# A change to a kernel

A Trainium2 kernel in raw Bass. Each change is traced through the code before it is run; then its result is given, and at the end why.

## The inputs

From the reference program:

~~~python
kernel_name = 'mk_seq_preln_d1_jaxref_r4_938cf9'
~~~

The reference program's inputs, by name, type and shape:

~~~text
L0_attn_hidden_states: float32 [8, 512, 512]
L0_attn_wq_a: float32 [384, 512]
L0_attn_q_norm_w: float32 [384]
L0_attn_wq_b: float32 [3072, 384]
L0_attn_wkv_a: float32 [192, 512]
L0_attn_kv_norm_w: float32 [128]
L0_attn_wkv_b: float32 [4096, 128]
L0_attn_wo: float32 [512, 2048]
L0_ffn_gate_w: float32 [512, 1536]
L0_ffn_up_w: float32 [512, 1536]
L0_ffn_down_w: float32 [1536, 512]
L0_ffn_gate_scale: float32 [1536]
L0_ffn_up_scale: float32 [1536]
L0_ffn_down_scale: float32 [512]
~~~

## The kernel

This version passes the check below. Parts that the changes do not touch are left out, as marked.

~~~python
from contextlib import ExitStack
import concourse.bass as bass
import numpy as np
from concourse import mybir
F32 = mybir.dt.float32
F16 = mybir.dt.float16
F8 = mybir.dt.float8e4
I32 = mybir.dt.int32
U16 = mybir.dt.uint16
ALU = mybir.AluOpType
ACT = mybir.ActivationFunctionType
AX_X = mybir.AxisListType.X
P = 128
B, S, H = 8, 512, 512
NH = 16
# ... lines 16 to 19 left out
NT = S // P
NK = H // P
# ... lines 22 to 24 left out
EPS_LN = 1e-5
# ... lines 26 to 43 left out
N_VO_SETUP = 2
def chunk_of(i):
    return i - 1 if 1 <= i <= NC_HEADS else None
def ffn_chunk(c):
    if c == 0:
        return NC_HEADS
# ... lines 50 to 56 stand in the diff
HB = H // 2
N_BLK = 7
W_B11, W_B21, W_T1, W_T2, W_T3, W_T4, W_B22 = range(N_BLK)
N_EARLY = 4
X_E1, X_O1, X_O2, X_S3, X_S1, X_S2, X_S4 = range(N_BLK)
EARLY = [(X_E1, W_B11, 0, True), (X_O1, W_B21, 2, True), (X_S1, W_T1, 1, True), (X_S2, W_T2, 0, False)]
# ... lines 63 to 70 left out
RSQRT_OPS = 9
RMS_N = RSQRT_OPS
def build(nc, x, w_a, w_pe, w_nope, w_k, w_v, w_o, norm_cols, kv_norm_row, w_ffn,
          gate_scale, up_scale, down_scale, ident_d, cos_d, sin_d, out):
    ctx = ExitStack()
    with ctx:
        def sb(name, shape, dt):
            return ctx.enter_context(nc.sbuf_tensor(name, shape, dt))
        def sem(name):
            return ctx.enter_context(nc.semaphore(name))
# ... lines 81 to 83 left out
        WVO = sb("WVO", [P, NH, 2, H], F16)
# ... lines 85 to 93 left out
        bn = sb("bn", [P, NT, 6], F32)
        mv = sb("mv", [P, NT, 2], F32)
# ... lines 96 to 98 left out
        rs_t = sb("rs_t", [P, 8], F32)
# ... lines 100 to 108 left out
        row_sum = sb("row_sum", [P, NT], F32)
        row_sq = sb("row_sq", [P, NT], F32)
        ARENA_B = 109056
        arena = sb("arena", [P, ARENA_B // 4], F32)
        def carve(at, dt, *shape):
            size = {F32: 4, F16: 2, F8: 1, U16: 2}[dt]
            n = int(np.prod(shape))
            assert at % 4 == 0 and n * size % 4 == 0 and at + n * size <= ARENA_B, (at, shape)
# ... lines 117 to 133 left out
        XN2 = carve(o_pbuf, F32, NT, H)
        TH = carve(o_pbuf, F32, 2, S)
        GT = carve(o_pbuf + 4096, F32, 2, S)
        YT = carve(o_pbuf, F32, NT, H)
        FT = carve(o_pbuf + 8192, F32, 2, S)
        FU = carve(o_pbuf + 12288, F16, 4, 2, S)
        DSC = carve(o_pbuf + 20480, F32, H)
        o_misc = take(6656)
        CT = carve(o_misc + 4608, F16, 2, S)
# ... lines 143 to 175 left out
        XR = carve(o_xr, F32, NT, H)
        XN = carve(o_xn, F32, NT, H)
        XT1 = carve(o_xn, F16, 2, NT, NK, P)
        STG = carve(o_xt, F16, 2, NT, H)
        STG_FIRST = WFF[:, 3 * NK * FF - 2 * NT * H:].rearrange("p (a t h) -> p a t h", a=2, t=NT)
        assert at[0] <= ARENA_B, at[0]
# ... lines 182 to 187 left out
        assert 8 * n_blk == 2 * N_DUO * 2 * H
# ... lines 189 to 198 left out
        o_gk = (3 * NK * FF - 2 * NT * H) // 2
        g_k = wff32[:, o_gk:o_gk + NH * KL].rearrange("p (h n) -> p h n", h=NH)
        g_kn = carve(o_qpe + 1024 + 4 * NH * KL, F32, KL)
        o_gv = (3 * NK * FF - 2 * NT * H) // 2 - NH * KL
# ... lines 203 to 206 left out
        f_b16 = [carve(o_misc + 2 * FC * i, F16, FC) for i in range(2)]
        f_clip = carve(o_misc + 4 * FC, F16, FC)
        def f_set(c):
            return c % 2 + (2 if c >= NC_HEADS else 0)
        bank = [ctx.enter_context(nc.psum_tensor(f"bank{i}", [P, 512], F32)) for i in range(4, 8)]
        SC = ctx.enter_context(nc.psum_tensor("scores", [P, 4, 512], F32))
# ... lines 213 to 218 stand in the diff
        SETUP_KBANK = (BQ, BT, BC, BO)
        KBANK = (SC[:, 0], SC[:, 1], SC[:, 3], BO)
        QBANK = (BQ, BQ, SC[:, 2], BT)
        VBANK_LAST = (BQ, BC)
        VBANK_LATE = (BQ, SC[:, 2])
        DBANK = (BO, BT, BC)
        def order_of_duo(b, j):
            return b * (NH * NT) + 8 * j + (NT if j == N_DUO - 1 else 0)
        def order_of_head(b, h):
            return b * (NH * NT) + (8 * (N_DUO - 1) if h == NH - 2 else (NH - 1) * NT)
# ... lines 229 to 240 left out
        def any_bank(n):
            return SC[:, n, :] if n < 4 else bank[n - 4][:, :]
        s = {n: sem(n) for n in (
# ... lines 244 to 246 left out
            "ln_chain", "set_chain", "rms_chain", "k_chain",
# ... lines 248 to 250 left out
            "lat", "qap", "qah", "qal", "mxr", "shift",
            "sp", "ex", "ph", "pl", "den", "rden", "ctp", "cth", "ctl", "outp", "outr",
            "gu", "th", "gt", "ft", "fh", "fl", "dn", "yt", "yo", "yv",
            "sq", "t_plain", "t_sum", "t_hi", "t_lo", "t_out", "dsn", "rdn", "nm", "nm3", "x_hi", "x_sum", "x_lo", "w_early", "w_late",
# ... lines 255 to 262 left out
        class Chain:
            def __init__(self, eng, name, base):
                self.eng, self.sem, self.base, self.n = eng, s[name], base, 0
            def add(self, ins):
                self.n += 1
                ins.then_inc(self.sem, 1)
            def wait(self):
                self.eng.wait_ge(self.sem, self.base + self.n)
            def link(self, ins):
                self.add(ins)
                self.wait()
        def tile(t):
            return slice(t * P, (t + 1) * P)
        def mul3(pe, dst, ls, rs, first, last):
            pe.matmul(dst, lhsT=ls(0), rhs=rs(0), start=first, stop=False)
            pe.matmul(dst, lhsT=ls(0), rhs=rs(1), start=False, stop=False)
            return pe.matmul(dst, lhsT=ls(1), rhs=rs(0), start=False, stop=last)
        def latent_banks(setup):
            q = [BO] + [SC[:, t] for t in range(1, NT)] if setup else list(QBANK)
            return {"q": q, "k": list(SETUP_KBANK) if setup else list(KBANK)}
        def latents_order(setup):
            return [(w, t) for w in "qk" for t in range(NT)] if setup else LATENTS
        def GBANK(c):
            return BO if c == 1 else BQ
        def UBANK(c):
            return BT if c == 1 else BC
# ... lines 289 to 309 left out
        def ab_step(m):
            hq, j = m // NQ, m % NQ
            dst = (BQ, BC, BT)[m][:, :] if m < N_AB_FIRST else SC[:, m % 3, :]
# ... lines 313 to 315 left out
        def vo_step(h):
            return (BC if h == 0 else BO if h == NH - 1 else BT)[:, :], lambda p: WVO[:, h, p, :], ncol[:, NQ:NQ + 1]
        @block.sync
        def _(sp):
# ... lines 320 to 346 left out
            def prob_rows_hi(g, par, half):
                two = slice(2 * half, 2 * half + 2)
                sp.wait_ge(s["ph"], NT * g + 2 * half + 2)
# ... lines 350 to 352 left out
            def prob_rows_lo(g, par, half):
                two = slice(2 * half, 2 * half + 2)
                sp.wait_ge(s["pl"], 2 * g + half + 1)
# ... lines 356 to 416 left out
            def query_rows(a, half):
                two = slice(2 * half, 2 * half + 2)
                for p, made in enumerate(("qsh", "qsl")):
                    sp.wait_ge(s[made], a * NT + 2 * half + 2)
# ... lines 421 to 442 left out
            def early_blocks(b, j):
                if j == 0:
                    sp.wait_ge(s["t_out"], 16 * N_DUO)
                    sp.wait_ge(s["outp"], b * (NH * NT))
                else:
                    sp.wait_ge(s["outp"], order_of_duo(b, j - 1) + N_EARLY)
                sp.dma_start(WB[:, :, 0:N_EARLY], w_duo[j, :, :, 0:N_EARLY]).then_inc(s["w_early"], 16)
            def late_blocks(b, j):
                if j > 0:
                    sp.wait_ge(s["outp"], order_of_duo(b, j - 1) + 8)
                sp.dma_start(WB[:, :, N_EARLY:], w_duo[j, :, :, N_EARLY:]).then_inc(s["w_late"], 16)
            def batch(b, last, first=False, plain=False, ahead=True):
                base = b * NH
                stg = STG_FIRST if first else STG
                for i in range(NH):
# ... lines 458 to 475 left out
                    if i == (0 if plain else 1) and not first:
                        sp.wait_ge(s["stored"], b * (16 * NT))
                        sp.dma_start(XR, xb[bass.ds(b, 1)].rearrange("a p t d -> (a p) t d")).then_inc(s["ld_res"], 16)
# ... lines 479 to 492 left out
                sp.dma_start(DSC, down_scale.rearrange("(a d) -> a d", a=1).broadcast_to((P, H))).then_inc(s["ld_dsc"], 16)
# ... lines 494 to 516 left out
                for t in range(NT):
# ... lines 518 to 521 left out
                    sp.dma_start(ob[bass.ds(b, 1), :, t].rearrange("a p d -> (a p) d"), XR[:, t]).then_inc(s["stored"], 16)
# ... lines 523 to 533 left out
            sp.dma_start(XR, x[0].rearrange("(t p) d -> p t d", p=P)).then_inc(s["ld_res"], 16)
# ... lines 535 to 549 left out
        def _(pe):
            def absorbed_weights(m):
# ... lines 552 to 554 left out
                if m < N_AB_FIRST:
                    pe.wait_ge(s["lat"], NT + (1, 3, 3)[m])
                elif m < 2 * N_AB_FIRST:
                    pe.wait_ge(s["lat"], m % 3 + 1)
# ... lines 559 to 568 left out
            def output_weights(h):
                if h == 0:
                    pe.wait_ge(s["ld_v"], 16)
                if h == NH - 1:
                    pe.wait_ge(s["outr"], (h - 2) * NT)
                elif h > 1:
                    pe.wait_ge(s["outr"], (h - 2) * NT + 2)
# ... lines 576 to 583 left out
            def latent(which, t, setup=False):
                xt = (lambda p, k: XT[:, p, k, tile(t)]) if setup else (lambda p, k: XT1[:, p, t, k, :])
                c0, c1 = (0, QL) if which == "q" else (QL, NA)
                dst = latent_banks(setup)[which][t][:, 0:c1 - c0]
                for k in range(NK):
                    m = mul3(pe, dst, lambda p: xt(p, k), lambda p: WA[:, p, k, c0:c1], k == 0, k == NK - 1)
                m.then_inc(s["qkv"], 1)
# ... lines 591 to 603 left out
            def setup_latents():
# ... lines 605 to 609 left out
                for t in range(NT):
                    if t == NT - 1:
                        pe.wait_ge(s["lat"], 1)
# ... lines 613 to 647 left out
            def absorb(h, g):
# ... lines 649 to 654 left out
                for j in range(NQ):
                    m = mul3(pe, BQ[:, :], lambda p: w(p, j), lambda p: QT[:, p, :, j, :], j == 0, j == NQ - 1)
                m.then_inc(s["qap"], 1)
            def scores(b, pair, par):
# ... lines 659 to 661 left out
                for t in range(NT):
                    if b >= B_PLAIN and 0 < pair * 2 + par < NH - 1:
                        pe.wait_ge(s["ex"], g * NT + (t - NT + 1))
                    elif not (isinstance(pair, int) and pair == 0 and par == 0):
                        pe.wait_ge(s["ph"], g * NT + (t - NT + 1))
                    elif isinstance(b, int) and b == 0:
# ... lines 668 to 671 left out
                    pe.matmul(SC[:, t, :], lhsT=Q1[rows, par, tile(t)], rhs=KB[rows, :], start=True, stop=False)
                for t in range(NT):
                    dst = SC[:, t, :]
                    pe.matmul(dst, lhsT=Q1[:, par, tile(t)], rhs=KA[:, :], start=False, stop=False)
                    mul3(pe, dst, lambda p: QA[:, par, p, tile(t)], lambda p: KT[:, p, :], False, True).then_inc(s["sp"], 1)
            def values(b, pair, par, dst=BC):
                g, n = b * NH + pair * 2 + par, b * N_CT + pair * 2 + par
                if b >= B_PLAIN and dst is BC:
# ... lines 680 to 682 left out
                    if h >= 3:
                        pe.wait_ge(s["outr"], order_of_duo(b, (h - 3) // 2) + (2 if h % 2 else 8))
                    else:
                        pe.wait_ge(s["outr"], b * (NH * NT))
                elif not (isinstance(g, int) and g == 0 or dst is BQ):
                    pe.wait_ge(s["outr"], g * NT)
# ... lines 689 to 707 left out
            def last_values(b, half):
                late = b >= B_PLAIN
                values_by_halves(b, 1, VBANK_LATE if late else VBANK_LAST, (
                    (s["outr"], order_of_duo(b, N_DUO - 1)) if late else (s["ctl"], b * N_CT + NH - 1),
                    (s["ph"], (b * NH + NH - 1) * NT + 3) if late else (s["outr"], (b * NH + NH - 2) * NT + 3)), (half,))
            def end_project_out(b, k, half):
# ... lines 714 to 717 left out
                for t in (2 * half, 2 * half + 1):
                    if k == 0:
                        pe.wait_ge(s["outr"], order_of_head(b, h) + (t - 2 if t < 3 else 0))
                    elif half:
                        pe.wait_ge(s["outr"], order_of_duo(b, N_DUO - 1) + (0 if t == 2 else 8))
                    mul3(pe, (OBANK_END, LAST_OUT)[k][t], lambda p: CT[:, p, tile(t)], lambda p: WVO[:, h, p, :], True,
                         True).then_inc(s["outp"], 1)
            def end_of_attention(b):
                final = NH // 2 - 1
                scores(b, final, 0)
                values(b, final - 1, 0)
                duo_early(b, N_DUO - 2, last=True)
                scores(b, final, 1)
                values(b, final - 1, 1)
                ph = (b * NH + NH - 1) * NT
                values_by_halves(b, 0, (BQ[:, :], BQ[:, :]), ((s["outr"], order_of_duo(b, N_DUO - 2) + 2),))
                duo_late(b, N_DUO - 2)
                last = ((s["ph"], ph + 1), (s["ph"], ph + 2))
# ... lines 736 to 739 left out
                pe.wait_ge(s["ph"], ph + NT)
                end_project_out(b, 1, 0)
                duo_late(b, N_DUO - 1, last=True)
                values_by_halves(b, 1, VBANK_END[1], last, (1,))
                end_project_out(b, 1, 1)
            def project_out(b, pair, par):
# ... lines 746 to 748 left out
                else:
                    w = lambda p: WVO.rearrange("p h a n -> p (h a n)")[:, bass.ds(h * (2 * H) + p * H, H)]
                final = isinstance(h, int) and h == NH - 1
                n = b * N_CT + h + 1
                for t in range(NT):
                    if t == 0:
                        pe.wait_ge(s["cth"], n)
                        pe.wait_ge(s["ctl"], n)
# ... lines 757 to 767 stand in the diff
                    for m, (p, q) in enumerate(((0, 0), (0, 1), (1, 0))):
                        r = pe.matmul(dst, lhsT=XP[j % 2][:, p, x, tile(t)], rhs=WB[:, q, w, :],
                                      start=(start and t == 0 and m == 0), stop=(m == 2), skip_group_check=True)
                return r
            def duo_early(b, j, parts=range(N_EARLY), last=False):
                n, base = (b - B_PLAIN) * N_DUO + j + 1, order_of_duo(b, j)
                for k, (x, w, bk, start) in enumerate(EARLY):
                    if k not in parts:
                        continue
                    if k == 0:
                        pe.wait_ge(s["w_early"], 16 * n)
                        pe.wait_ge(s["ctl"], b * N_CT + 2 * j + 2)
                        pe.wait_ge(s["outr"], base - (3 if j == N_DUO - 1 else 0))
# ... lines 781 to 784 left out
                    elif x == X_O1:
                        pe.wait_ge(s["cth"], b * N_CT + min(2 * j + 3, 2 * N_DUO))
                        pe.wait_ge(s["ctl"], b * N_CT + min(2 * j + 3, 2 * N_DUO))
                        pe.wait_ge(s["outr"], base - (1 if j == N_DUO - 1 else 0))
                    if x == X_S2:
                        pe.wait_ge(s["outr"], base + 1)
                    duo_product(j, x, w, BQ if x == X_O1 and last else DBANK[bk], start).then_inc(s["outp"], 1)
            def duo_late(b, j, last=False):
                n, base = (b - B_PLAIN) * N_DUO + j + 1, order_of_duo(b, j)
                pe.wait_ge(s["w_late"], 16 * n)
                if not last:
                    pe.wait_ge(s["outr"], base + 4)
                for x, w, bk, start in (LATE[1:] + LATE[:1]) if last else LATE:
                    if last:
                        pe.wait_ge(s["outr"], base + (4 if x == X_S3 else 3))
                    if x == X_O2:
                        pe.wait_ge(s["cth"], b * N_CT + min(2 * j + 4, 2 * N_DUO))
                        pe.wait_ge(s["ctl"], b * N_CT + min(2 * j + 4, 2 * N_DUO))
                    duo_product(j, x, w, DBANK[bk], start).then_inc(s["outp"], 2 if x == X_S3 else 1)
            def duo_step(b, i):
# ... lines 805 to 814 left out
                elif i >= 5:
                    duo_late(b, (i - 5) // 2)
# ... lines 817 to 830 left out
            def attention(b, last, first):
# ... lines 832 to 851 left out
                elif first:
# ... lines 853 to 861 left out
                final = NH // 2 - 1
                if first:
                    output_weights(NH - 2)
                scores(b, final, 0)
                if first:
                    output_weights(NH - 1)
                if b >= B_PLAIN:
                    values(b, final - 1, 0)
                    duo_early(b, N_DUO - 2, (0,))
                else:
                    values(b, final - 1, 1)
                lat = (b + 1) * (2 * NT)
                pe.wait_ge(s["xt1"], (b + 1) * 64)
                pe.wait_ge(s["qal"], base + NH)
                latent("q", 0)
                if b >= B_PLAIN:
                    duo_early(b, N_DUO - 2, (1, 2, 3))
                scores(b, final, 1)
                if first:
                    pe.wait_ge(s["w_lo"], N_W + NH)
                if b >= B_PLAIN:
                    values(b, final - 1, 1)
                else:
                    project_out(b, final - 1, 1)
                pe.wait_ge(s["lat"], lat + 1)
                values(b, final, 0, BQ)
                if b >= B_PLAIN:
                    duo_late(b, N_DUO - 2)
                ph = (base + NH - 1) * NT
                pe.wait_ge(s["ph"], ph + 1)
                latent("k", 0)
                pe.wait_ge(s["ph"], ph + 2)
                latent("k", 1)
                project_out(b, final, 0)
                if b >= B_PLAIN:
# ... lines 897 to 912 stand in the diff
                u = b + 1
                def rounded(n):
                    if first:
                        pe.wait_ge(s["f_free"], n)
                def first_gates(half, chunks):
                    rounded(2)
                    c0, c1 = 2 * half * P, 2 * half * P + 2 * P
                    for p, made in enumerate(("xth", "xtl")):
                        pe.wait_ge(s[made], u * NT + c1 // P)
                        for c in chunks:
                            if last and half == 0 and p == 0:
                                pe.wait_ge(s["outr"], B * NH * NT - (2 if c else 0))
# ... lines 925 to 941 left out
                def down(c):
# ... lines 943 to 945 left out
                    for t in range(NT):
                        for p in range(2):
                            m = pe.matmul(SC[:, t, :], lhsT=FU[:, c % 4, p, tile(t)], rhs=WD[:, c, :],
# ... lines 949 to 953 left out
                def downs_by_tile(order):
                    for c, t in order:
# ... lines 956 to 958 left out
                        for p in range(2):
                            m = pe.matmul(SC[:, t, :], lhsT=FU[:, c % 4, p, tile(t)], rhs=WD[:, c, :], start=False,
# ... lines 961 to 966 left out
                if last:
                    pe.wait_ge(s["ph"], B * NH * NT)
                    pe.wait_ge(s["outr"], order_of_duo(b, N_DUO - 1) + 7)
                    keep_warm(4, SC[:, 2])
                    for t in range(2):
                        x_transposes(u, t, XN2)
                    keep_warm(3, SC[:, 3])
                    first_gates(0, (1, 0))
                    keep_warm(6, SC[:, 0])
                    for t in range(2, NT):
                        x_transposes(u, t, XN2)
                    keep_warm(3, SC[:, 0])
                    first_gates(1, (0, 1))
                else:
                    for t in range(NT):
# ... lines 982 to 988 stand in the diff
                for c in range(1, NF):
                    if c == 1 and not last:
                        pe.wait_ge(s["lat"], (b + 1) * (2 * NT) + 2 * NT)
                    if c > 1 or not last:
                        gate_up(c)
                    if last and c == NF - 2:
                        downs_by_tile(FIRST_DOWNS)
                    elif c >= 2 and not (last and c == NF - 1):
# ... lines 997 to 1022 left out
        def _(act):
# ... lines 1024 to 1061 left out
            def x_hi(u, tiles=range(NT)):
                for t in tiles:
                    act.wait_ge(s["xtp"], u * NT + t + 1)
                    act.activation(XT[:, 0, :, tile(t)], SC[:, t, :].rearrange("p (k n) -> p k n", k=NK), ACT.Copy,
                                   scale=XS).then_inc(s["xth"], 1)
            def latent(a, i, setup=False):
                which, t = latents_order(setup)[i]
                n, raw = (QL, QN[:, t, :]) if which == "q" else (KL, KRAW[:, t, :])
                src = latent_banks(setup)[which][t]
                act.wait_ge(s["qkv"], a * (2 * NT) + (i + 1))
                if not (setup and i == 0):
                    act.wait_ge(s["ssq"], a * (2 * NT) + i)
                col = 0 if which == "q" else 1
                act.activation(JUNK[:, 0:n], src[:, 0:n], ACT.Square, scale=float(PROJ / np.sqrt(n)),
                               accum_out=ss[:, t, col:col + 1]).then_inc(s["ssq"], 1)
                act.activation(raw, src[:, 0:QL if which == "q" else KL + DR], ACT.Copy).then_inc(s["lat"], 1)
# ... lines 1078 to 1083 left out
            def queries_hi(a, t):
                if isinstance(a, int) and a == 0:
                    act.wait_ge(s["set_chain"], RMS_N)
                elif t == 0:
# ... lines 1088 to 1128 left out
            def probs(g, par, first, landed=None, context_of=None):
                for t in range(NT):
# ... lines 1131 to 1133 left out
                    if not first and t % 2 == 0:
                        act.wait_ge(s["pl"], 2 * g - 1 + t // 2)
# ... lines 1136 to 1139 left out
                    act.activation(PH[:, par, t, :], SC[:, t, :], ACT.Exp, scale=EXP_SCALE,
                                   bias=shift[:, t:t + 1]).then_inc(s["ph"], 1)
            def probs_divided(b, i):
                g, par, n = b * NH + i, i % 2, (b - B_PLAIN) * (2 * N_DUO) + i
                for t in range(NT):
                    act.wait_ge(s["shift"], NT * g + t + 1)
                    if i > 1 and t % 2 == 0:
                        act.wait_ge(s["pl"], 2 * (b * NH + exps_free(i)) + 1 + t // 2)
# ... lines 1148 to 1151 left out
                for t in range(NT):
# ... lines 1153 to 1157 left out
                    if t == NT - 1 or t == NT - 2 and i < N_TWO:
                        act.wait_ge(s["nm3"], by_pool(b, i, t))
                        act.activation(PH[:, par, t, :], exps(i)[:, t, :], ACT.Copy).then_inc(s["ph"], 1)
                    else:
                        act.activation(PH[:, par, t, :], exps(i)[:, t, :], ACT.Copy,
                                       scale=rden_duo[:, par, t:t + 1]).then_inc(s["ph"], 1)
# ... lines 1164 to 1176 left out
            def sum_hi(j):
                act.wait_ge(s["t_sum"], 10 * (j + 1))
                act.wait_ge(s["outp"], (NH + 2 * j + 2) * NT)
# ... lines 1180 to 1182 left out
            def context_hi(b, i):
                j = i // 2
                act.wait_ge(s["cth"], b * N_CT + i + 1)
                if i % 2 == 0:
                    act.wait_ge(s["outp"], b * (NH * NT) + max(0, 8 * j - 8))
                    act.activation(XP[j % 2][:, 0, X_E1], BC[:, 0:HB], ACT.Copy, scale=1.0 / NS).then_inc(s["x_hi"], 1)
                else:
                    x = slice(X_O1, X_O2 + 1)
                    act.activation(XP[j % 2][:, 0, x], BC[:, :].rearrange("p (m n) -> p m n", m=2), ACT.Copy,
                                   scale=1.0 / NS).then_inc(s["x_hi"], 1)
            def context_half_hi(b, half):
# ... lines 1194 to 1196 left out
                act.wait_ge(s["outp"], order_of_head(b, NH - 2) + 2 + 2 * half)
                act.activation(CT[:, 0, cols], VBANK_END[1][half][:, cols], ACT.Copy, scale=CS).then_inc(s["cth"], 1)
            def squares(b, t, made):
                if t == 0:
                    act.wait_ge(s["pl"], (b + 1) * 2 * NH)
                act.wait_ge(s["outr"], made)
                act.activation(XN2[:, t, :], XR[:, t, :], ACT.Square, scale=-float(H), bias=row_sum[:, t:t + 1],
                               accum_out=row_sq[:, t:t + 1]).then_inc(s["sq"], 1)
            def next_rows_hi(b, t):
                act.wait_ge(s["x32"], b * NT + t + 1)
                if t == 0:
                    act.wait_ge(s["qpel"], (b + 1) * N_ROT)
                    act.wait_ge(s["pl"], 2 * (b * NH + STG_STEPS[0]))
# ... lines 1210 to 1212 left out
            def attention(b, last, first, plain):
# ... lines 1214 to 1228 left out
                elif plain:
# ... lines 1230 to 1242 left out
                elif plain:
# ... lines 1244 to 1255 left out
                for k in range(2):
# ... lines 1257 to 1269 left out
                    if not last:
                        latent(b + 1, k)
# ... lines 1272 to 1274 left out
                elif plain:
                    sum_hi(N_DUO - 1)
                if last:
                    made = order_of_duo(b, N_DUO - 1)
                    context_half_hi(b, 0)
                    context_half_hi(b, 1)
                    squares(b, 0, made + 6)
                    squares(b, 1, made + 7)
                    x_hi(b + 1, (0, 1))
                    squares(b, 2, made + 11)
# ... lines 1285 to 1295 stand in the diff
                x_hi(b + 1, (2, 3))
                latent(b + 1, 2 * NT - 1)
            def ffn(b, last, first):
                def tanh(c):
                    par = c % 2
                    act.wait_ge(s["gu"], 2 * (b * NF + c) + 1)
                    act.activation(TH[:, par, :], GBANK(c)[:, :], ACT.Tanh, scale=gsc[:, c:c + 1]).then_inc(s["th"], 1)
# ... lines 1303 to 1344 left out
            for i in range(3):
                latent(0, i, True)
# ... lines 1347 to 1349 left out
            for i in range(3, 6):
                latent(0, i, True)
            queries_hi(0, 0)
            queries_hi(0, 1)
            latent(0, 6, True)
            queries_hi(0, 2)
            queries_hi(0, 3)
            latent(0, 7, True)
# ... lines 1358 to 1367 left out
        def _(dve):
            def split_lo(dst, src, scale, hi):
                return dve.scalar_tensor_tensor(out=dst, in0=src, scalar=scale, in1=hi, op0=ALU.mult, op1=ALU.subtract)
# ... lines 1371 to 1390 left out
            def rsqrt(ch, v, n, eps, ops=range(RSQRT_OPS), at=0, out=None, scale=1.0, of=None):
                ve, y, t, u = rs_v[:, at:at + n], rs_y[:, at:at + n], rs_t[:, at:at + n], rs_u[:, at:at + n]
                as_v = (lambda a: a.rearrange("p (a b) -> p a b", a=v.shape[1])) if len(v.shape) == 3 else lambda a: a
                third = float(np.sqrt(0.375 * scale))
                for k in ops:
                    if k == 0 and of is not None:
                        ch.link(dve.tensor_scalar(as_v(ve), v, of, eps, ALU.mult, ALU.add))
                    elif k == 0:
                        ch.link(dve.tensor_scalar(as_v(ve), v, eps, None, ALU.add))
                    elif k == 1:
                        ch.link(dve.tensor_scalar(y.bitcast(I32), ve.bitcast(I32), -0.5, float(RSQRT_MAGIC), ALU.mult,
                                                  ALU.add))
                    elif k in (2, 6):
                        ch.link(dve.tensor_tensor(t, y, y, ALU.mult))
                    elif k == 3:
                        ch.link(dve.scalar_tensor_tensor(out=t, in0=t, scalar=third, in1=ve, op0=ALU.mult, op1=ALU.mult))
                    elif k == 4:
                        ch.link(dve.scalar_tensor_tensor(out=u, in0=t, scalar=-1.25 * scale / third, in1=t, op0=ALU.add,
                                                         op1=ALU.mult))
                    elif k == 5:
                        ch.link(dve.scalar_tensor_tensor(out=y, in0=u, scalar=1.875 * scale, in1=y, op0=ALU.add,
                                                         op1=ALU.mult))
                    elif k == 7:
                        ch.link(dve.scalar_tensor_tensor(out=t, in0=t, scalar=-0.5 / scale ** 2, in1=ve, op0=ALU.mult,
                                                         op1=ALU.mult))
                    else:
                        ch.link(dve.scalar_tensor_tensor(out=y if out is None else out, in0=as_v(t) if out is not None else t,
                                                         scalar=1.5, in1=as_v(y) if out is not None else y, op0=ALU.add,
                                                         op1=ALU.mult))
            LN_N = 9 + RSQRT_OPS
            LN2_N = 1 + RSQRT_OPS
            assert LN_N == 18
            def setup_stats():
                ch = Chain(dve, "ln_chain", 0)
# ... lines 1425 to 1427 left out
                ch.wait()
# ... lines 1429 to 1431 left out
                ch.wait()
                rsqrt(ch, mv[:, :, 1], NT, EPS_LN)
                assert ch.n == LN_N
            def layer_norm(dst, src, tiles=range(NT)):
                for t in tiles:
                    dve.tensor_scalar(dst[:, t, :], src[:, t, :], mv[:, t, 0:1], rs_y[:, t:t + 1], ALU.subtract,
                                      ALU.mult).then_inc(s["xn"], 1)
# ... lines 1439 to 1444 left out
            def next_norm(b, part):
                done = (0, 2, 4, 9, 15)[part]
                ch = Chain(dve, "ln1_chain", b * LN1_N + done)
                if part < 2:
# ... lines 1449 to 1451 left out
                    ch.wait()
                elif part == 2:
# ... lines 1454 to 1456 left out
                    ch.wait()
# ... lines 1458 to 1461 left out
            def next_rows(b, t):
                if t == 0:
                    dve.wait_ge(s["ln1_chain"], (b + 1) * LN1_N)
                dve.tensor_scalar(XN[:, t, :], XN[:, t, :], mv[:, t, 0:1], rs_x[:, t:t + 1], ALU.subtract,
                                  ALU.mult).then_inc(s["x32"], 1)
            def latents_norm(a, part):
# ... lines 1468 to 1470 left out
                ch = Chain(dve, "rms_chain", (a - 1) * RMS_N + first)
                rsqrt(ch, ss[:, :, :], 2 * NT, EPS_RMS, range(first, end), out=rs_s[:, :, :], scale=QS * PROJ)
                if end == RSQRT_OPS:
                    assert first + ch.n == RMS_N
                    dve.wait_ge(s["lat"], (a + 1) * 2 * NT)
            def setup_roots(col, first=0, end=RSQRT_OPS):
                if first == 0:
                    dve.wait_ge(s["ssq"], (col + 1) * NT)
                ch = Chain(dve, "set_chain", col * RMS_N + first)
                rsqrt(ch, ss[:, :, col], NT, EPS_RMS, range(first, end), at=col * NT, out=rs_s[:, :, col],
                      scale=QS * PROJ)
                if end == RSQRT_OPS:
                    dve.wait_ge(s["lat"], (col + 1) * NT)
# ... lines 1484 to 1516 left out
            def setup_queries_and_keys():
# ... lines 1518 to 1527 left out
                rot_products(0, 0, SC[:, 0, :])
                rot_products(0, 1, SC[:, 1, :])
                rot_products(0, 2, SC[:, 2, :])
# ... lines 1531 to 1534 left out
                rot_products(0, 3, SC[:, 3, :])
# ... lines 1536 to 1544 left out
            def maxima(g):
                for t in range(NT):
                    dve.wait_ge(s["sp"], NT * g + t + 1)
                    dve.tensor_reduce(mx[:, t:t + 1], SC[:, t, :], AX_X, ALU.max).then_inc(s["mxr"], 1)
                    dve.wait_ge(s["mxr"], NT * g + t + 1)
                    dve.tensor_scalar(shift[:, t:t + 1], mx[:, t:t + 1], -EXP_SCALE, LN_BOOST, ALU.mult,
                                      ALU.add).then_inc(s["shift"], 1)
            def sums_of_head(g, par, to=rden):
                dve.wait_ge(s["ex"], NT * g + NT)
                dve.tensor_scalar(dsum[:], esum[:, par, :], KS * VS * CS, None, ALU.mult).then_inc(s["den"], 1)
# ... lines 1555 to 1559 left out
            def context(n, cols, src=BC, hi=True):
                if hi:
                    dve.wait_ge(s["ctp"], n + 1)
                    dve.tensor_scalar(CT[:, 0, cols], src[:, cols], CS, None, ALU.mult).then_inc(s["cth"], 1)
                dve.wait_ge(s["cth"], n + 1)
                split_lo(CT[:, 1, cols], src[:, cols], CS, CT[:, 0, cols]).then_inc(s["ctl"], 1)
            def add_out(g, t, banks=OBANK, by=rden, sums=None):
                done = g * NT if g < B_PLAIN * NH else order_of_head(g // NH, g % NH)
                if t == 0:
                    dve.wait_ge(s["rden"], sums_done(g))
                    if g >= B_PLAIN * NH:
                        dve.wait_ge(s["outr"], done)
                dve.wait_ge(s["outp"], done + t + 1)
                dve.scalar_tensor_tensor(out=XR[:, t, :], in0=banks[t], scalar=by[:, t:t + 1],
                                         in1=XR[:, t, :], op0=ALU.mult, op1=ALU.add, accum_out=sums).then_inc(s["outr"], 1)
            def reciprocals(b, i, halves=range(2)):
                g, par = b * NH + i, i % 2
                for half in halves:
                    two = slice(2 * half, 2 * half + 2)
                    dve.wait_ge(s["ex"], NT * g + 2 * half + 2)
                    for t in (2 * half, 2 * half + 1):
                        dve.tensor_scalar(dsum_duo[:, par, t:t + 1], esum[:, par, t:t + 1], 1.0 / NS, None,
                                          ALU.mult).then_inc(s["dsn"], 1)
                    dve.wait_ge(s["dsn"], ((b - B_PLAIN) * (2 * N_DUO) + i) * 4 + 2 * half + 2)
                    dve.reciprocal(rden_duo[:, par, two], dsum_duo[:, par, two]).then_inc(s["rdn"], 1)
            def context_rows(b, i):
# ... lines 1586 to 1593 left out
                dve.tensor_scalar(x, BC[:, :].rearrange("p (m n) -> p m n", m=2), 1.0 / NS, None,
                                  ALU.mult).then_inc(s["cth"], 1)
            def context_lo(b, i):
                j, par = i // 2, i % 2
                dve.wait_ge(s["x_hi"], (b - B_PLAIN) * 2 * N_DUO + i + 1)
                if par:
                    x = slice(X_O1, X_O2 + 1)
                    split_lo(XP[j % 2][:, 1, x], BC[:, :].rearrange("p (m n) -> p m n", m=2), 1.0 / NS,
                             XP[j % 2][:, 0, x]).then_inc(s["ctl"], 1)
                else:
                    split_lo(XP[j % 2][:, 1, X_E1], BC[:, 0:HB], 1.0 / NS, XP[j % 2][:, 0, X_E1]).then_inc(s["ctl"], 1)
            def add_block(b, j, k, bank=None):
                base = order_of_duo(b, j)
                if j == 0 and k == 0:
                    dve.wait_ge(s["ld_res"], b * 16 + 16)
                dve.wait_ge(s["outp"], base + k + 1)
                if k == 0:
                    dve.wait_ge(s["outr"], base)
                if k in (1, 7):
                    dve.wait_ge(s["outr"], base + (1 if k == 1 else 5))
                add_to(k, DBANK[ADDS[k][0]] if bank is None else bank)
            def add_to(k, bank):
                _, i, n = ADDS[k]
                to = XR[:, 2 * i:2 * i + 2, n * HB:(n + 1) * HB]
# ... lines 1618 to 1624 stand in the diff
                for k in ks:
                    add_block(b, j, k)
            def duo_step(b, i):
                g = b * NH + i
                maxima(g)
                reciprocals(b, i, (0,))
# ... lines 1631 to 1637 left out
                if i >= 4 and i % 2 == 0:
                    duo_adds(b, (i - 4) // 2, (0,))
                if i == 5:
                    duo_adds(b, 0, (2, 3))
                if i >= 2:
                    context_lo(b, i - 2)
                if i >= 4 and i % 2 == 0:
                    duo_adds(b, (i - 4) // 2, (1,) if i == 4 else (1, 2, 3))
                elif i >= 5:
                    duo_adds(b, (i - 5) // 2, (4, 5, 6, 7))
            def head_step(i, b, par, ahead=True, chunk=None, part=None, weights=False, rot=None):
# ... lines 1649 to 1662 left out
                for t in range(NT):
                    add_out(g - 1, t)
# ... lines 1665 to 1671 left out
            def attention(b, last, first):
# ... lines 1673 to 1688 left out
                elif b < B_PLAIN:
# ... lines 1690 to 1701 left out
                        duo_step(b, i)
                        continue
                    head_step(i, b, i % 2, chunk=chunk_of(i) if first else None, part=part,
                              weights=first, rot=N_ROT - 1 if first and i == 2 else None)
                    if not first and 7 <= i < 7 + NT:
                        next_rows(b, i - 7)
# ... lines 1708 to 1714 stand in the diff
                        dve.wait_ge(s["rden"], sums_done(g))
                    dve.wait_ge(s["outp"], d + (5, 6, 11, 12)[t])
                    dve.wait_ge(s["outr"], d + (5, 5, 10, 10)[t])
                    dve.scalar_tensor_tensor(out=XR[:, t, :], in0=LAST_OUT[t], scalar=rden_end[:, t:t + 1],
                                             in1=XR[:, t, :], op0=ALU.mult, op1=ALU.add,
                                             accum_out=row_sum[:, t:t + 1]).then_inc(s["outr"], 1)
                def norm(half):
                    two = (2 * half, 2 * half + 1)
# ... lines 1723 to 1729 stand in the diff
                maxima(g - 1)
                qa_lo(g, 1)
                context_rows(b, NH - 4)
                add_block(b, N_DUO - 2, 0)
                add_block(b, N_DUO - 2, 1, BQ)
                context_lo(b, NH - 4)
                duo_adds(b, N_DUO - 2, (2, 3))
# ... lines 1737 to 1743 left out
                duo_adds(b, N_DUO - 2, (4, 5, 6, 7))
                for t in range(NT):
                    add_out(g - 1, t, OBANK_END)
                duo_adds(b, N_DUO - 1, (0,))
                context(n + 1, cols[0], VBANK_END[1][0], False)
                duo_adds(b, N_DUO - 1, (1, 2, 3))
# ... lines 1750 to 1764 left out
            def last_of_attention(b, first):
# ... lines 1766 to 1769 left out
                if b >= B_PLAIN:
                    qa_lo(g, 1)
                    context_rows(b, NH - 4)
                    duo_adds(b, N_DUO - 2, (0,))
                    context_lo(b, NH - 4)
                    duo_adds(b, N_DUO - 2, (1, 2, 3))
# ... lines 1776 to 1787 left out
                else:
                    for t in range(NT):
                        add_out(g - 2, t)
# ... lines 1791 to 1795 left out
                if b >= B_PLAIN:
                    duo_adds(b, N_DUO - 2, (4, 5, 6, 7))
                for t in range(NT):
                    add_out(g - 1, t, OBANK if b < B_PLAIN else OBANK_END)
                sums_of_head(g, 1)
                if first:
                    round_chunk(chunk_of(NH - 1))
                half_context = lambda half: context(n + half, slice(2 * half * P, 2 * half * P + 2 * P),
                                                    (VBANK_LAST if b < B_PLAIN else VBANK_LATE)[half])
# ... lines 1805 to 1824 stand in the diff
                def tile_step(c):
                    n, par = b * NF + c, c % 2
                    dve.wait_ge(s["th"], n + 1)
                    dve.scalar_tensor_tensor(out=GT[:, par, :], in0=TH[:, par, :], scalar=1.0, in1=GBANK(c)[:, :],
                                             op0=ALU.add, op1=ALU.mult).then_inc(s["gt"], 1)
                    dve.wait_ge(s["gt"], n + 1)
# ... lines 1831 to 1833 left out
                    dve.scalar_tensor_tensor(out=FT[:, par, :], in0=UBANK(c)[:, :], scalar=usc[:, c:c + 1],
                                             in1=GT[:, par, :], op0=ALU.mult, op1=ALU.mult).then_inc(s["ft"], 1)
                for c in range(NF):
                    made = ffn_made(c) if first else None
                    chunk = ffn_chunk(c) if first else None
                    if made is not None:
                        clip_chunk(made)
                    if chunk is not None and c != 2:
                        round_chunk(chunk)
                    if made is not None:
                        join_chunk(made)
# ... lines 1845 to 1872 left out
                for t in range(NT):
                    dve.wait_ge(s["dn"], b * (NF - 1 + NT) + NF - 1 + t + 1)
                    dve.scalar_tensor_tensor(out=YT[:, t], in0=SC[:, t, :], scalar=1.0 / FS, in1=DSC, op0=ALU.mult,
                                             op1=ALU.mult).then_inc(s["yt"], 1)
                    if last and t >= 2:
                        dve.wait_ge(s["yt"], b * NT + t + 1)
                        dve.tensor_tensor(XR[:, t, :], XR[:, t, :], YT[:, t], ALU.add).then_inc(s["yv"], 1)
# ... lines 1880 to 1891 left out
            cc = Chain(dve, "c_cols", 0)
            cc.add(dve.tensor_scalar(ncol[:, 0:NQ], ncol[:, 0:NQ], WS, None, ALU.mult))
            cc.add(dve.tensor_scalar(ncol[:, NQ:NQ + 1], ncol[:, NQ:NQ + 1], VS, None, ALU.mult))
# ... lines 1895 to 1898 left out
            cc.add(dve.scalar_tensor_tensor(out=usc[:], in0=usc[:], scalar=FS / (2 * XS * XS), in1=gsc[:],
                                            op0=ALU.mult, op1=ALU.mult))
            cc.wait()
            cc.link(dve.tensor_scalar(gsc[:], gsc[:], 0.5 / XS, None, ALU.mult))
# ... lines 1903 to 1908 left out
        def _(pool):
# ... lines 1910 to 1917 left out
            def keys_rotate(a):
                pool.wait_ge(s["lat"], (a + 1) * 2 * NT)
                kc = Chain(pool, "k_chain", a * 6)
                pair = KPE.rearrange("p t (d two) -> p t d two", two=2)
                prod = [KTR[:, n].rearrange("p (t d) -> p t d", t=NT) for n in range(4)]
                for n, (e, tab) in enumerate(((0, cosT), (1, sinT), (0, sinT), (1, cosT))):
                    kc.add(pool.tensor_tensor(prod[n], pair[:, :, :, e], tab[:], ALU.mult))
                kc.wait()
# ... lines 1926 to 1928 left out
                kc.wait()
# ... lines 1930 to 1935 left out
            def head(g, par, halves=range(2)):
                for half in halves:
                    two = slice(2 * half, 2 * half + 2)
                    pool.wait_ge(s["ex"], NT * g + 2 * half + 2)
                    pool.wait_ge(s["ph"], NT * g + 2 * half + 2)
                    pool.tensor_tensor(PL[:, par, two, :], P32[:, two, :], PH[:, par, two, :],
                                       ALU.subtract).then_inc(s["pl"], 1)
# ... lines 1943 to 1952 left out
            def next_norm(b, t, stg):
# ... lines 1954 to 1957 left out
                pool.tensor_scalar(XN[:, t, :], XN[:, t, :], mv[:, t, 0:1], rs_x[:, t:t + 1], ALU.subtract,
                                   ALU.mult).then_inc(s["x32"], 1)
# ... lines 1960 to 1997 left out
            def head_divided(b, i):
# ... lines 1999 to 2001 left out
                for t in (NT - 2, NT - 1) if i < N_TWO else (NT - 1,):
                    pool.tensor_tensor(exps(i)[:, t, :], exps(i)[:, t, :], rden_duo[:, par, t:t + 1].broadcast_to((P, S)),
                                       ALU.mult).then_inc(s["nm3"], 1)
# ... lines 2005 to 2008 left out
                for half in range(2):
# ... lines 2010 to 2013 left out
                    pool.wait_ge(s["ph"], NT * g + 2 * half + 2)
                    pool.tensor_tensor(PL[:, par, two, :], exps(i)[:, two, :], PH[:, par, two, :],
                                       ALU.subtract).then_inc(s["pl"], 1)
# ... lines 2017 to 2049 left out
            def context_sums_rest(b, j):
                k = (b - B_PLAIN) * (5 * N_DUO) + 5 * j
                pool.wait_ge(s["outp"], b * (NH * NT) + max(0, 8 * j - 8))
# ... lines 2053 to 2093 left out
            def ffn(b, last, first):
# ... lines 2095 to 2107 left out
                for t in range(2 if last else NT):
                    pool.wait_ge(s["yt"], b * NT + t + 1)
                    pool.tensor_tensor(XR[:, t, :], XR[:, t, :], YT[:, t], ALU.add).then_inc(s["yo"], 1)
# ... lines 2111 to 2114 left out
            pool.tensor_tensor(g_k, g_k, g_kn.unsqueeze(1).broadcast_to((P, NH, KL)), ALU.mult).then_inc(s["k_scaled"], 1)
# ... lines 2116 to 2146 left out
    def add(name, a):
        a = np.ascontiguousarray(a)
        arrays[name] = a
        args.append(nc.dram_tensor(name, a.shape, mybir.dt.from_np(a.dtype), kind="ExternalInput").ap())
# ... lines 2151 to 2175 left out
~~~

## The check

Each version is built for the chip and then run in the instruction-level simulator with its race detector on. The run must end, and the outputs must be finite and agree with the reference within bounds. A version can fail by a data race, a semaphore race, a deadlock, NaN or inf, wrong values, a read of memory that it has not written, or a refusal by the build. The simulator fills memory that was never written with NaN and refuses most reads of bytes that still belong to an earlier tile.

## Change 1, to the kernel above

~~~diff
--- before.py
+++ after.py
@@ -50,7 +50,7 @@
     return NC_HEADS + c - 1 if 2 <= c <= NC_FF - NC_HEADS else None
 def ffn_made(c):
     return ffn_chunk(c - 1) if c >= 1 else NC_HEADS - 1
-LATENTS = [("q", 0), ("k", 0), ("k", 1), ("k", 2), ("q", 1), ("q", 2), ("q", 3), ("k", 3)]
+LATENTS = [("q", 0), ("k", 0), ("k", 1), ("q", 1), ("q", 2), ("k", 2), ("q", 3), ("k", 3)]
 N_CT = NH + 1
 B_PLAIN = 2
 N_DUO = NH // 2 - 1
@@ -213,6 +213,7 @@
         BQ, BC, BO, BT = bank
         OBANK = tuple(v[:, :] for v in (BO, BT, BC, BO))
         OBANK_END = tuple(v[:, :] for v in (BO, BT, BC, BQ))
+        OBANK_LATE = tuple(v[:, :] for v in (BT, BC, BO, BT))
         LAST_OUT = (SC[:, 2], SC[:, 3], BQ[:, :], BC[:, :])
         VBANK_END = ((BQ[:, :], BC[:, :]), (SC[:, 0], SC[:, 1]))
         RBANK = (BO[:, :], BT[:, :])
@@ -757,11 +758,14 @@
                     if t == 2 and final:
                         pe.wait_ge(s["cth"], n + 1)
                         pe.wait_ge(s["ctl"], n + 1)
-                    if b >= B_PLAIN and (t < 3 or final):
-                        pe.wait_ge(s["outr"], order_of_head(b, h) + (t - 2 if t < 3 else 1))
+                    if b >= B_PLAIN and final:
+                        pe.wait_ge(s["outr"], order_of_head(b, h) + (-3, -2, 0, 1)[t])
+                    elif b >= B_PLAIN and t < 3:
+                        pe.wait_ge(s["outr"], order_of_head(b, h) + t - 2)
                     elif b < B_PLAIN and t == 3:
                         pe.wait_ge(s["outr"], g * NT + 1)
-                    mul3(pe, (OBANK_END if b >= B_PLAIN and not final else OBANK)[t], lambda p: CT[:, p, tile(t)], w, True, True).then_inc(s["outp"], 1)
+                    banks = OBANK if b < B_PLAIN else OBANK_LATE if final else OBANK_END
+                    mul3(pe, banks[t], lambda p: CT[:, p, tile(t)], w, True, True).then_inc(s["outp"], 1)
             def duo_product(j, x, w, bank, start):
                 for t in range(2):
                     dst = bank[:, t * HB:(t + 1) * HB]
@@ -897,16 +901,16 @@
                     duo_early(b, N_DUO - 1)
                 else:
                     last_values(b, 0)
-                pe.wait_ge(s["ph"], ph + 4)
-                latent("k", 2)
                 if b >= B_PLAIN:
                     last_values(b, 0)
-                    duo_late(b, N_DUO - 1)
+                    duo_late(b, N_DUO - 1, last=True)
                 last_values(b, 1)
                 project_out(b, final, 1)
                 latent("q", 1)
                 pe.wait_ge(s["ph"], ph + 3)
                 latent("q", 2)
+                pe.wait_ge(s["ph"], ph + 4)
+                latent("k", 2)
                 pe.wait_ge(s["outr"], ph + 2)
                 latent("q", 3)
             def ffn(b, last, first):
@@ -982,7 +986,7 @@
                         if t == 2:
                             pe.wait_ge(s["outr"], (b + 1) * (NH * NT))
                             latent("k", 3)
-                        pe.wait_ge(s["lat"], (b + 1) * (2 * NT) + (2, 3, 6, 6)[t])
+                        pe.wait_ge(s["lat"], (b + 1) * (2 * NT) + (2, 3, 5, 6)[t])
                         x_transposes(u, t, XN2)
                     first_gates(0, (0,))
                     first_gates(1, (0,))
@@ -1285,11 +1289,7 @@
                     squares(b, 3, made + 12)
                     x_hi(b + 1, (2, 3))
                     return
-                latent(b + 1, 2)
-                latent(b + 1, 3)
-                for t in range(NT):
-                    squares(b, t, (b * NH + NH - 1) * NT + t + 1)
-                for i in range(4, 2 * NT - 2):
+                for i in range(2, 2 * NT - 2):
                     latent(b + 1, i)
                 x_hi(b + 1, (0, 1))
                 latent(b + 1, 2 * NT - 2)
@@ -1618,7 +1618,9 @@
                 dve.scalar_tensor_tensor(out=to, in0=bank[:, :].rearrange("p (t n) -> p t n", t=2),
                                          scalar=1.0 / (KS * VS), in1=to, op0=ALU.mult, op1=ALU.add).then_inc(s["outr"], 1)
             def add_last(b, k, done):
-                dve.wait_ge(s["outp"], order_of_duo(b, N_DUO - 1) + (10 if k in (4, 5) else k + 1))
+                add_late(b, k, 10 if k in (4, 5) else k + 1, done)
+            def add_late(b, k, made, done):
+                dve.wait_ge(s["outp"], order_of_duo(b, N_DUO - 1) + made)
                 dve.wait_ge(s["outr"], order_of_duo(b, N_DUO - 1) + done)
                 add_to(k, DBANK[ADDS[k][0]])
             def duo_adds(b, j, ks):
@@ -1708,7 +1710,7 @@
             def end_of_attention(b):
                 g, u, n = b * NH + NH - 1, b + 1, b * N_CT + NH - 1
                 cols = [slice(2 * half * P, 2 * half * P + 2 * P) for half in range(2)]
-                ch = Chain(dve, "ln_chain", LN_N + b * LN2_N)
+                ch = Chain(dve, "ln_chain", u * LN_N)
                 d = order_of_duo(b, N_DUO - 1)
                 def residual(t):
                     if t == 0:
@@ -1723,7 +1725,7 @@
                     pair = slice(two[0], two[1] + 1)
                     dve.wait_ge(s["outr"], d + (7, 12)[half])
                     ch.add(dve.tensor_scalar(mv[:, pair, 0], row_sum[:, pair], 1.0 / H, None, ALU.mult))
-                    dve.wait_ge(s["sq"], b * NT + 2 * half + 2)
+                    dve.wait_ge(s["sq"], 2 * half + 2)
                     ch.wait()
                     rsqrt(ch, row_sq[:, pair], 2, EPS_LN, at=two[0], of=1.0 / H ** 3)
                     layer_norm(XN2, XR, two)
@@ -1805,20 +1807,28 @@
                 if b >= B_PLAIN:
                     duo_adds(b, N_DUO - 1, (0, 1, 2, 3))
                     half_context(0)
-                    duo_adds(b, N_DUO - 1, (4, 5, 6, 7))
+                    for k, done in ((6, 4), (7, 4), (4, 6), (5, 4)):
+                        add_late(b, k, 8 if k in (4, 5) else k - 1, done)
                     half_context(1)
                 else:
                     half_context(0)
                     half_context(1)
-                ch = Chain(dve, "ln_chain", LN_N + b * LN2_N)
+                ch = Chain(dve, "ln_chain", u * LN_N)
+                banks = OBANK if b < B_PLAIN else OBANK_LATE
+                add_out(g, 0, banks)
                 for t in range(NT):
-                    add_out(g, t, sums=row_sum[:, t:t + 1])
-                dve.wait_ge(s["outr"], g * NT + NT)
-                ch.add(dve.tensor_scalar(mv[:, :, 0], row_sum[:], 1.0 / H, None, ALU.mult))
-                dve.wait_ge(s["sq"], (b + 1) * NT)
+                    if t < NT - 1:
+                        add_out(g, t + 1, banks)
+                    dve.wait_ge(s["outr"], g * NT + t + 1)
+                    ch.add(dve.bn_stats(bn[:, t, :], XR[:, t, :]))
                 ch.wait()
-                rsqrt(ch, row_sq[:], NT, EPS_LN, of=1.0 / H ** 3)
-                assert ch.n == LN2_N
+                ch.add(dve.memset(rs_t[:, 0:NT], 0.0))
+                for t in range(NT):
+                    ch.add(dve.bn_aggr(mv[:, t, :], bn[:, t, :]))
+                ch.wait()
+                rsqrt(ch, mv[:, :, 1], NT, EPS_LN)
+                assert ch.n == LN_N
+                dve.wait_ge(s["pl"], (b + 1) * 2 * NH)
                 layer_norm(XN2, XR)
                 x_lo(u)
             def ffn(b, last, first):
~~~

### Trace

1. The diff, hunk by hunk.
- `LATENTS` is reordered to q0, k0, k1, q1, q2, k2, q3, k3.
- `OBANK_LATE` = (BT, BC, BO, BT) is new.
- `project_out`: for `b >= B_PLAIN` and the final head, the `outr` waits become order + (-3, -2, 0, 1), and the banks become `OBANK_LATE`.
- PE attention: `latent("k", 2)` moves behind q2, and the last `duo_late` takes `last=True`.
- PE ffn: the `lat` waits become (2, 3, 5, 6).
- ACT: the four `squares` of non-last batches go, and latents 2 to 5 run in one loop.
- DVE: `add_late` is added, the `ln_chain` base becomes `u * LN_N`, and the `sq` wait becomes `2 * half + 2`.
- `last_of_attention`: adds run in the order 6, 7, 4, 5. Statistics come from `bn_stats`/`bn_aggr` on `bn`, `mv`, `rs_t`, and a `pl` wait is added.

2. Latent order. PE issues q0, k0, k1, then q1, q2, k2, q3, and k3 in the ffn. ACT takes them by `qkv` as `LATENTS` lists them, so both orders agree. `latent("k", 2)` writes `KBANK[2]` = SC3 after `ph + 4`, hence after the exponentials of tile 3. The transposes take SC0..SC3. Their last latent readers are k0 (second), k1 (third), q2 (fifth) and k2 (sixth). The waits (2, 3, 5, 6) match exactly.

3. Chain counts. The new block gives 4 `bn_stats`, 1 memset, 4 `bn_aggr` and 9 rsqrt operations, 18 in all, which satisfies `assert ch.n == LN_N`. Setup leaves 18. Batch 0 starts at base 18, and the last batch starts at 8 * 18 = 144 = 18 + 7 * 18. The memset of `rs_t` is complete at `ch.wait()` before rsqrt writes it. The bases agree with the increments.

4. `sq` now has increments only from the last batch's `squares`, 4 in total. `norm(0)` waits for 2 and `norm(1)` for 4, so neither wait is left without its increments.

5. The removed `squares` held the wait on `pl` at (b+1)*2*NH before XN2 overwrote the probability area. DVE now has `dve.wait_ge(s["pl"], (b + 1) * 2 * NH)` before `layer_norm(XN2, XR)`. `row_sum` and `row_sq` are no longer read in these batches. `bn_stats` of tile t reads XR behind `outr` g*NT + t + 1, which covers that tile's `add_out`. This replacement holds.

6. Late duo adds, batch offset dropped: `order_of_duo(b, 6)` is 48 + 4 = 52. Early products bring `outp` to 56. With `last=True` the sequence is LATE[1], LATE[2], then X_S3, which gives 57, 58, 60. `add_late` waits 52 + 5 for k = 6, 52 + 6 for k = 7 and 52 + 8 for k = 4 and 5. The counts match. k = 4 waits `outr` 58, so it follows k = 7, the pair that `add_block` also orders (`k in (1, 7)`). `duo_late` needs `outr` 55 and 56, which adds 0 to 3 supply, and `half_context(0)` has its values issued before `duo_late`. No cycle appears.

7. Which bank belongs to which late add? `LATE` and `ADDS` are left out. The old waits tell: BO after 58 (k = 4, 5), BT after 59 (k = 6), BC after 60 (k = 7). In the new order `outr` 57 frees BT, 58 frees BC and 60 frees BO. Tile 0 goes to BT at 60 - 3 = 57, tile 1 to BC at 58, tile 2 to BO at 60. Tile 3 reuses BT at 61, after `add_out(g, 0)` has read it. Inside `project_out` each write is covered.

8. Who writes those banks next? Take a batch with b >= 2 that is not last. After `project_out(b, final, 1)` PE issues:
- `latent("q", 1)` into BQ, whose context reader finished by the `ctl` wait;
- `latent("q", 2)` into SC2, read by the second half context, closed by the `ctl` n + 1 wait at t == 2;
- `latent("k", 2)` into SC3;
- `pe.wait_ge(s["outr"], ph + 2)` and `latent("q", 3)`.

`QBANK` is (BQ, BQ, SC[:, 2], BT), so q3 writes BT. Here ph = (base + 15) * 4, offset 60, and the wait is for `outr` 62.

9. Does `outr` 62 release BT? `add_out` increments once per tile: tile 0 gives 61, tile 1 gives 62, tile 2 gives 63, tile 3 gives 64. With the old `OBANK`, BT held tile 1, so 62 was exact. With `OBANK_LATE`, BT holds tiles 0 and 3, and tile 3's reader is the fourth add, complete only at 64. At `outr` 62 DVE may still have `add_out(g, 2)` and `add_out(g, 3)` to do, with `bn_stats` between them.

10. Can another wait close this? The visible body of `latent` runs straight into `mul3` and only increments `qkv`. The `ph + 3` and `ph + 4` waits concern exponentials. The `outr` wait for (b+1)*64 stands later, before `latent("k", 3)`. ACT's earlier latents do not depend on the adds. PE queue order puts q3's matmuls after tile 3's product but says nothing of the DVE read. So q3's starting matmul overwrites the BT columns that `add_out(g, 3)` reads as `banks[3]`, with nothing between them. The Trainium skill's PSUM page says a TensorE write and a VectorE read in one bank and quadrant must be guarded by semaphore, and that a clash returns wrong data.

11. Remaining places. For b < `B_PLAIN`, `OBANK` still holds tile 1 in BT, so 62 suffices there. k3 writes BO behind (b+1)*64. The ffn's BQ user follows q1, read by ACT at `lat` 4, below the awaited 6. `last_of_attention` does not serve the last batch, where `end_of_attention` runs with its own banks.

12. Weighing. Counters, chains and the probability area hold together. The one break is the q3 latent against tile 3's residual add in BT, in every batch from 2 up to the one before last. The missing order is there on any schedule, so the race detector should report it. Corrupted residual rows would be the later symptom. The forecast is a data race on bank BT.

Verdict before the run: it fails with a data race (chance of passing: 4 in 100).

### Result

The version failed with a data race.

~~~text
PsumBankConflict: PSUM bank conflict (core 0): PE WRITE(bank7) and the earlier DVE READ(bank7) both use PSUM bank 3, partitions 0-31, and nothing orders them: the earlier instruction is DVE instruction #1309 and engine PE is only synchronized with DVE instructions through #1305.
Prior Instruction I-21792 : DVE TensorScalarPtr wait:S[outp]>=192 out=[dt.float32@arena_set+20608:[[27264, 128], [1, 512]]] in=[dt.float32@bank7_set:[[512, 128], [1, 512]], dt.float32@rden_set+3:[[4, 128], [1, 1]], dt.float32@arena_set+20608:[[27264, 128], [1, 512]]] op0=AluOpType.mult reverse0=False op1=AluOpType.add reverse1=False apply_transpose=False is_tensor_scalar_addr=False is_scalar_tensor_tensor=True is_tensor_tensor_scan=False negate_second_output=False  update:S[outr]++1
Current Instruction I-6597 :  PE Matmult wait:S[outr]>=190 out=[dt.float32@bank7_set:[[512, 128], [1, 384]]] in=[dt.float16@WA_set:[[4608, 128], [1, 384]], dt.float16@arena_set+43776:[[54528, 128], [1, 128]]] start_tensor_calc=True stop_tensor_calc=False tile_size=(128, 128) tile_position=(0, 0) 
~~~

## Trying a fix

Steps 8 to 10 found this fault. The `bank7` of the message is BT. For b = 2, ph = 188: the PE write waits for `outr` 190, the DVE read for `outp` 192, tile 3's product. From b = 2 on the wait must reach `ph + NT`.

~~~diff
--- before.py
+++ after.py
@@ -912,5 +912,5 @@
                 pe.wait_ge(s["ph"], ph + 4)
                 latent("k", 2)
-                pe.wait_ge(s["outr"], ph + 2)
+                pe.wait_ge(s["outr"], ph + (NT if b >= B_PLAIN else 2))
                 latent("q", 3)
             def ffn(b, last, first):
~~~

From batch 2 on, `outr` reaches `ph + 4` only when tile 3's add has read BT, so `latent("q", 3)` can no longer meet it. Earlier batches keep tile 1 in BT and their wait. The four adds need only products issued before q3 and come before the layer norm on DVE, so no cycle is seen. The remaining risk is a second fault in left-out lines, such as `ADDS` or readers of `mv`. Chance of passing: 85 in 100.

The patched version passed the check.

The run confirms that q3's wait was the fault and that no second fault showed; the patched version was not run on a chip. It cures: `outr` at `ph + NT` is tile 3's own add. It gives up q3's overlap with the last two adds from batch 2 on. "The four adds need only products issued before q3" is too narrow: `add_out` also waits for `rden` and `outr` at tile 0.

## Why change 1 failed

A wait that hands a bank on has to count the last read of that bank, or an increment ordered after that read. Before the change BT held only tile 1 of the final head's output, so the wait for `ph + 2` was exact.

The rule is on the Trainium skill's PSUM page: a TensorE write and a VectorE read in one bank and quadrant need a semaphore between them. By that page an overlap on a chip raises `PSUM_COLLISION` and gives wrong data, so a chip is exposed as well.

The trace in hindsight. The forecast was right. Step 9 decided it: "BT holds tiles 0 and 3", while the wait stops at offset 62 and tile 3's add completes only at 64.

`LATE` and `ADDS` are left out. Step 6 assumes that `LATE` begins with `X_S3`, and step 7 infers each add's bank from the old waits.

The result settles the q3 doubt and bears out step 10, that nothing between orders the pair. The patched version's pass is consistent with the closures on chain counts, `sq`, `pl` and the late duo adds, since the patch touches none of those lines. The trace named no second fault, and none showed.

To carry over. When a change alters which PSUM bank each output tile uses, recount every later wait that releases a bank against the last tile now placed in it, including waits the diff leaves untouched, such as `ph + 2` before `latent("q", 3)`.
